# A change to a kernel

A Trainium2 kernel in raw Bass. Each change is traced through the code before it is run; then its result is given, and at the end why.

## The inputs

From the reference program:

~~~python
kernel_name = 'mk_flamingo_gated_d2_seqx_r8_2fed6c'
~~~

The reference program's inputs, by name, type and shape:

~~~text
x: float32 [8, 128, 256]
ctx_2048: float32 [8, 128, 256]
g_xattn: float32 [2]
g_ffn: float32 [2]
L0_xattn_ssm_kernel: float32 [16, 256]
L0_xattn_D: float32 [16]
L0_ffn_w_gate: float32 [256, 8]
L0_ffn_w_gate_up: float32 [8, 256, 256]
L0_ffn_w_down: float32 [8, 128, 256]
L0_ffn_w_sh_gate_up: float32 [256, 1024]
L0_ffn_w_sh_down: float32 [512, 256]
L1_ffn_w_router: float32 [256, 32]
L1_ffn_corr_bias: float32 [32]
L1_ffn_gate_w: float32 [32, 256, 176]
L1_ffn_up_w: float32 [32, 256, 176]
L1_ffn_down_w: float32 [32, 176, 256]
L1_ffn_sh_gate_w: float32 [256, 352]
L1_ffn_sh_up_w: float32 [256, 352]
L1_ffn_sh_down_w: float32 [352, 256]
~~~

## The kernel

This version passes the check below. Parts that the changes do not touch are left out, as marked.

~~~python
from contextlib import ExitStack
import numpy as np
import concourse.bass as bass
from concourse import mybir
from concourse.alu_op_type import AluOpType as ALU
F32 = mybir.dt.float32
F32R = mybir.dt.float32r
BF16 = mybir.dt.bfloat16
U32 = mybir.dt.uint32
ACT = mybir.ActivationFunctionType
AX = mybir.AxisListType
P = 128
B, S, D = 8, 128, 256
T = B * S
KT = D // P
HALF = 512
NHALF = T // HALF
HB = HALF // S
A_HEADS, A_HD = 16, 8
C_HEADS, C_HD = 16, 16
# ... lines 21 to 26 stand in the diff
LOWEST = -3.0e38
EXPERTS = [8, 32]
TOPK = [2, 6]
GROUPS, GSIZE, TOPG = 8, 4, 4
HID = [128, 176]
SHARED = [4, 3]
# ... lines 33 to 35 left out
GU = 2 * KT * P
WCOLS = GU + D
def build(nc, a, out):
    with ExitStack() as ctx:
        def sb(name, shape, dt=F32):
            return ctx.enter_context(nc.sbuf_tensor(name, shape, dt))
        def sem(name):
            return ctx.enter_context(nc.semaphore(name))
        X = sb("X", [P, B, D])
        xh = sb("xh", [P, B, D])
        xT_hi = sb("xT_hi", [P, KT, T], F32R)
        xT_lo = sb("xT_lo", [P, KT, T], F32R)
        ident = sb("ident", [P, P])
        ident_bf = sb("ident_bf", [P, P], BF16)
        gates = sb("gates", [P, 4])
        tgates = sb("tgates", [P, 4])
        bnst = sb("bnst", [P, B, 6])
        mv = sb("mv", [P, B, 2])
        rstd = sb("rstd", [P, B])
        nt1 = sb("nt1", [P, B])
        nt2 = sb("nt2", [P, B])
        magic = sb("magic", [P, B], U32)
# ... lines 58 to 70 stand in the diff
        w_lo = [sb(f"w_lo{k}", [P, WCOLS], F32R) for k in range(2)]
        ARENA = 15 * 1024
        arena = sb("arena", [P, ARENA])
        at = [0]
        def take(*shape):
            n = int(np.prod(shape))
            v = arena[:, at[0]:at[0] + n]
            at[0] += n
            assert at[0] <= ARENA, at[0]
            if len(shape) == 1:
                return v
# ... lines 82 to 89 stand in the diff
        oA = take(KT * B, S)
        at[0] = 0
        sg = take(T)
        hh = take(T)
# ... lines 94 to 101 stand in the diff
        gmask = take(B, GROUPS)
        at[0] = 0
        Sm = [take(HQ, S) for _ in range(2)]
        Pm = [[take(HQ, S) for _ in range(NQ)] for _ in range(2)]
        PTs = [take(HQ, S) for _ in range(2)]
        qc = [take(KT, S) for _ in range(2)]
        xr = [take(D) for _ in range(2)]
        mx = [take(HQ) for _ in range(2)]
        oC = take(C_HEADS, C_HD)
        rC = [take(C_HEADS) for _ in range(2)]
        psum = ctx.enter_context(nc.psum_tensor("psum", [P, 8, HALF], F32))
# ... lines 113 to 119 stand in the diff
        norm_ready = sem("norm_ready")
# ... lines 121 to 160 stand in the diff
                for t in range(KT):
                    sp.dma_start(KBD[rows, :, t, h, :], a["ctx_T"][t, rows]).then_inc(in_kbd, 16)
            def expert_loads(n):
                q, R = L[n], ROUTED[n]
                def weights(t, k):
                    sp.wait_ge(q["wlo_d"], t + 1)
                    sp.dma_start(w_raw[:, k, :], a[f"w{n}"][t + 2]).then_inc(w_in[n][k], 16)
# ... lines 168 to 178 left out
                if n == 0:
                    sp.dma_start(comb_dram[0], combT[0:EXPERTS[0], :]).then_inc(q["comb_out"], 16)
                else:
                    rep = HID[1] // CHUNK
# ... lines 183 to 192 stand in the diff
                        t = 2 * i + (SHARED[n] + k)
                        weights(t, (SHARED[n] + k) % 2)
                        sp.wait_ge(q["sc_done"], 4 * i + 2 * (k + 1))
# ... lines 196 to 201 left out
            for q in range(B // 2):
                sp.wait_ge(x_new, 8 + q + 1)
                sp.dma_start(out[2 * q:2 * q + 2].rearrange("b s d -> s b d"), X[:, 2 * q:2 * q + 2, :]).then_inc(out_done, 16)
# ... lines 205 to 227 stand in the diff
                    pool.wait_ge(conv_done, h - 1)
                src = kT3[:, :, bass.ds(h * A_HD, A_HD)]
                pool.tensor_tensor(kv[k], src.unsqueeze(3).broadcast_to([P, KT * B, A_HD, A_HD]),
                                   src.unsqueeze(2).broadcast_to([P, KT * B, A_HD, A_HD]), ALU.mult).then_inc(kv_ready, 1)
            pool.wait_ge(in_kT, 16)
            for k in range(2):
                key_value(k, k, True)
# ... lines 235 to 253 stand in the diff
                    act.wait_ge(w_in[n][k], 16 * (t // 2 + 1) if landed is None else landed)
                    if not (isinstance(t, int) and t < 2):
                        act.wait_ge(q["gu_done"], 2 * t - 2)
                    act.copy(w_hi[k][:, :GU], w_raw[:, k, :GU]).then_inc(q["whi_gu"], 1)
                def step(t, k, landed=None, last=False):
                    if not last:
                        split_gu(t + 1, 1 - k, landed)
                    if not (isinstance(t, int) and t < 2):
                        act.wait_ge(q["down_done"], t - 1)
                    act.copy(w_hi[k][:, GU:], w_raw[:, k, GU:]).then_inc(q["whi_d"], 1)
                    for h in range(NHALF):
                        act.wait_ge(q["gu_done"], 2 * t + (h + 1))
                        act.activation(sg[:, h * HALF:(h + 1) * HALF], bank[2 * h], ACT.Silu).then_inc(q["silu_done"], 1)
                    for h in range(NHALF):
# ... lines 268 to 277 stand in the diff
                    act.activation(rt[1][:, :, 0:E], rt[0][:, :, 0:E], ACT.Exp).then_inc(q["router_act"], 1)
                else:
# ... lines 280 to 300 stand in the diff
                act.wait_ge(q_T, b + 1)
                act.copy(qc[k], bank[6][:, 0:D].rearrange("p (t s) -> p t s", t=KT)).then_inc(q_out, 1)
            def exponentials(b, k, j):
                act.wait_ge(sm_ready, NQ * b + (j + 1))
# ... lines 305 to 326 left out
        def _(dve):
            class Chain:
                def __init__(self):
                    self.n = 0
                def add(self, ins):
                    ins.then_inc(dve_step, 1)
                    self.n += 1
                def wait(self):
                    dve.wait_ge(dve_step, self.n)
                def link(self, ins):
                    self.add(ins)
                    self.wait()
            chain = Chain()
            link = chain.link
# ... lines 341 to 426 stand in the diff
                link(dve.tensor_reduce(rs[0], logits, AX.X, ALU.max))
                dve.tensor_tensor(rt[0][:, :, 0:E], logits, over(rs[0], E), ALU.subtract).then_inc(q["router_in"], 1)
            def route0(q):
                E, K = EXPERTS[0], TOPK[0]
                e, p, sel, c = (rt[k][:, :, 0:E] for k in (1, 2, 3, 4))
# ... lines 432 to 435 left out
                top_mask(p, E, K, sel)
                link(dve.tensor_tensor(c, p, sel, ALU.mult))
# ... lines 438 to 446 stand in the diff
                hi2, lo2 = (rt[k].rearrange("p b e -> p (b e)")[:, 0:B * GROUPS * 2] for k in (4, 5))
                chain.add(dve.tensor_tensor(hi2, pair[:, :, 0], pair[:, :, 1], ALU.max))
                chain.add(dve.tensor_tensor(lo2, pair[:, :, 0], pair[:, :, 1], ALU.min))
                chain.wait()
# ... lines 451 to 460 left out
                fill = rt[4].rearrange("p b e -> p (b e)")[:, 0:B * GROUPS]
                gm = gmask.rearrange("p b g -> p (b g)")
                link(dve.tensor_scalar(fill, gm, 1.0, -LOWEST, ALU.subtract, ALU.mult))
# ... lines 464 to 470 stand in the diff
                def split_gu(t, k):
                    dve.wait_ge(q["whi_gu"], t + 1)
                    dve.tensor_tensor(w_lo[k][:, :GU], w_raw[:, k, :GU], w_hi[k][:, :GU].bitcast(F32),
                                      ALU.subtract).then_inc(q["wlo_gu"], 1)
                def step(t, k, r=None, last=False):
# ... lines 476 to 480 left out
                    for h in range(NHALF):
# ... lines 482 to 486 left out
                            dve.tensor_tensor(hh[:, cols], sg[:, cols], bank[2 * h + 1], ALU.mult).then_inc(q["h_done"], 1)
                        else:
                            index, slot, landed = r
                            if h == 0:
                                dve.wait_ge(c_in[n][slot], landed)
                            dve.tensor_tensor(hh[:, cols], sg[:, cols], cb[slot][:, cols], ALU.mult).then_inc(q["sc_done"], 1)
                            dve.wait_ge(q["sc_done"], 2 * index + (h + 1))
                            dve.tensor_tensor(hh[:, cols], hh[:, cols], bank[2 * h + 1], ALU.mult).then_inc(q["h_done"], 1)
                    for h in range(NHALF):
                        cols = slice(h * HALF, (h + 1) * HALF)
# ... lines 497 to 525 stand in the diff
            def less_maximum(b, j, first=False):
                scores = bank[j].rearrange("p (h s) -> p h s", h=HQ)
                dve.wait_ge(s_ready, NQ * b + (j + 1))
# ... lines 529 to 533 left out
            def add_heads(b):
                o = bank[7][:, 0:C_HEADS * (C_HD + 1)].rearrange("p (h c) -> p h c", h=C_HEADS)
                dve.wait_ge(pv_ready, b + 1)
                dve.reciprocal(rC[0], o[:, :, C_HD]).then_inc(o_out, 1)
                dve.wait_ge(o_out, 4 * b + 1)
                dve.tensor_scalar(rC[1], rC[0], tgates[:, 1:2], None, ALU.mult).then_inc(o_out, 1)
                dve.wait_ge(o_out, 4 * b + 2)
                dve.tensor_tensor(oC, o[:, :, 0:C_HD], over(rC[1], C_HD), ALU.mult).then_inc(o_out, 1)
# ... lines 542 to 561 stand in the diff
                    attend(2 * i + (1 + k), (1 + k) % 2)
# ... lines 563 to 600 stand in the diff
                    for t in range(KT):
                        c = (b % 2) * D + t * P
                        mm = pe.transpose(bank[q][:, c:c + P], oA[:, t * B + b, :], ident[:])
# ... lines 604 to 614 stand in the diff
                        for g in range(2):
                            m = 0
                            for c in range(KT):
                                w = slice((g * KT + c) * P, (g * KT + c + 1) * P)
                                for wp, xp in ((w_hi[k], xT_hi), (w_hi[k], xT_lo), (w_lo[k], xT_hi)):
                                    mm = pe.matmul(bank[2 * h + g], wp[:, w], xp[:, c, x], start=m == 0, stop=m == 3 * KT - 1)
                                    m += 1
                        mm.then_inc(q["gu_done"], 1)
                def down(t, k, first=False, last=False):
                    pe.wait_ge(q["wlo_d"], t + 1)
                    for h in range(NHALF):
                        pe.wait_ge(q["hlo_done"], 2 * t + (h + 1))
                        x = slice(h * HALF, (h + 1) * HALF)
                        for c in range(KT):
                            w = slice(GU + c * P, GU + (c + 1) * P)
# ... lines 630 to 660 stand in the diff
                    for k in range(2):
                        gate_up(2 * i + (S0 + k), (S0 + k) % 2)
                        down(2 * i + (S0 + k - 1), (S0 + k - 1) % 2)
                for t in range(N - 2, N):
                    gate_up(t, t % 2)
# ... lines 666 to 673 stand in the diff
                            mm = pe.transpose(bank[p][:, c:c + P], yT[:, t, b * S:(b + 1) * S], ident[:])
                    mm.then_inc(q["yT_ready"], 1)
            experts(0, 1, 1)
            def queries(b, k):
# ... lines 678 to 680 left out
                for t in range(KT):
                    mm = pe.transpose(bank[6][:, t * S:(t + 1) * S], xr[k][:, t * P:(t + 1) * P], ident[:])
                mm.then_inc(q_T, 1)
            def scores(b, k, j, first=False):
                if j == 0:
                    pe.wait_ge(q_out, b + 1)
                if not first:
                    pe.wait_ge(sm_ready, NQ * b + (j + 1 - NQ))
                t, h = j // (NQ // KT), HQ * (j % (NQ // KT))
# ... lines 690 to 695 stand in the diff
                        scores(b + 1, 1 - k, j)
                    pe.wait_ge(exp_done, NQ * b + (j + 1))
                    if not (first and j < 2):
                        pe.wait_ge(pt_out, NQ * b + (j - 1))
                    for h in range(HQ):
                        mm = pe.transpose(bank[4 + j % 2][:, h * S:(h + 1) * S], Pm[k][j][:, h, :], ident[:])
# ... lines 702 to 717 stand in the diff
            for j in range(NQ):
                scores(0, 0, j, first=True)
            attend(0, 0, first=True)
            with pe.Fori(0, 2) as i:
                for k in range(2):
                    attend(2 * i + (1 + k), (1 + k) % 2)
# ... lines 724 to 729 stand in the diff
    g, u = (w.reshape(KT, P, n, P).transpose(2, 1, 0, 3).reshape(n, P, KT * P) for w in (gate, up))
    return np.concatenate([g, u, down.reshape(n, P, D)], axis=2)
def _flat(w):
    return w.transpose(1, 0, 2).reshape(D, -1)
def _lay_out(i):
    pad = SHARED[1] * P - i["L1_ffn_sh_gate_w"].shape[1]
# ... lines 736 to 738 left out
    ctx_v = np.ones((S, B, C_HEADS, C_HD + 1), np.float32)
    ctx_v[..., :C_HD] = i["ctx_2048"].transpose(1, 0, 2).reshape(S, B, C_HEADS, C_HD)
    return {
        "x": i["x"],
# ... lines 743 to 749 stand in the diff
        "wr1": i["L1_ffn_w_router"].reshape(KT, P, -1).transpose(1, 0, 2),
        "bias1": i["L1_ffn_corr_bias"],
# ... lines 752 to 771 left out
~~~

## The check

Each version is built for the chip and then run in the instruction-level simulator with its race detector on. The run must end, and the outputs must be finite and agree with the reference within bounds. A version can fail by a data race, a semaphore race, a deadlock, NaN or inf, wrong values, a read of memory that it has not written, or a refusal by the build. The simulator fills memory that was never written with NaN and refuses most reads of bytes that still belong to an earlier tile. The race detector takes semaphore waits and drains, with what follows from them, as order. Queue order serves between TensorE's matmuls and transposes, except in the row-tile case below; on another engine it does not order a compute instruction's write after an earlier compute instruction's read, whatever the distance. It also counts as data races, when nothing orders them, two engines on one PSUM bank and 32-partition quadrant, reads included; two matmuls from different row tiles of one tiling mode into one bank and quadrant; and two Pool instructions in which different Q7 cores both read or both write the same 16 partitions, the cores being counted from each operand's start partition. A wait on an engine's compute instruction covers its earlier compute instructions. Most reads of SBUF or PSUM bytes last written under another tensor's name are refused, padding included.

## Change 1, to the kernel above

~~~diff
--- before.py
+++ after.py
@@ -21,6 +21,7 @@
 TH = P // C_HD
 HQ = 4
 NQ = C_HEADS // HQ
+TOEP = 4
 EPS = 1e-5
 RSQRT_MAGIC = 0x5F3759DF
 MASK = -10000.0 * C_HD ** 0.5
@@ -58,13 +59,11 @@
         V = sb("V", [P, B, C_HEADS, C_HD + 1])
         KBD = sb("KBD", [P, B, KT, TH, S])
         cmask = sb("cmask", [P, HQ, S], BF16)
-        anti = sb("anti", [P, D])
-        skipD = sb("skipD", [P, A_HEADS])
+        lag_rows = sb("lag_rows", [A_HEADS, P + D])
+        skip = sb("skip", [A_HEADS, 1])
         w_raw = sb("w_raw", [P, 2, WCOLS])
         bias1 = sb("bias1", [P, EXPERTS[1]])
         wr = [sb(f"wr{n}", [P, KT, EXPERTS[n]]) for n in range(2)]
-        wr_hi = [sb(f"wr_hi{n}", [P, KT, EXPERTS[n]], F32R) for n in range(2)]
-        wr_lo = [sb(f"wr_lo{n}", [P, KT, EXPERTS[n]], F32R) for n in range(2)]
         h_hi = [sb(f"h_hi{k}", [P, T], F32R) for k in range(2)]
         h_lo = [sb(f"h_lo{k}", [P, T], F32R) for k in range(2)]
         w_hi = [sb(f"w_hi{k}", [P, WCOLS], F32R) for k in range(2)]
@@ -82,8 +81,7 @@
             names = "abcd"[:len(shape)]
             return v.rearrange(f"p ({' '.join(names)}) -> p {' '.join(names)}", **dict(zip(names, shape)))
         kT = take(KT, B, S)
-        toep = take(A_HEADS, D)
-        toepD = [take(D) for _ in range(2)]
+        toep = [take(D) for _ in range(TOEP)]
         kv = [take(KT * B, A_HD, A_HD) for _ in range(2)]
         prod = [take(KT * B, A_HD, A_HD) for _ in range(2)]
         qT = take(KT, T)
@@ -94,8 +92,12 @@
         cb = [take(T) for _ in range(2)]
         combT = take(T)
         yT = take(KT, T)
+        xT = take(KT, T)
         rt = [take(B, EXPERTS[1]) for _ in range(8)]
-        scan = [take(B, 16 + EXPERTS[1]) for _ in range(2)]
+        half_words = take(5, B, 16 + EXPERTS[1]).rearrange("p n b e -> p (n b e)").bitcast(BF16)
+        counts = half_words.rearrange("p (n b e) -> p n b e", n=10, b=B)
+        scan = [counts[:, n, :, :] for n in range(2)]
+        ties, picked = counts[:, 2, :, 0:EXPERTS[1]], counts[:, 3, :, 0:EXPERTS[1]]
         top8 = take(B, 8)
         rs = [take(B) for _ in range(3)]
         comb = take(B, EXPERTS[1])
@@ -113,7 +115,8 @@
         bank = [psum[:, k, :] for k in range(8)]
         in_x, in_kT, in_V, in_gates, in_small, in_kbd = (sem(n) for n in
             ("in_x", "in_kT", "in_V", "in_gates", "in_small", "in_kbd"))
-        in_toep = [sem(f"in_toep{k}") for k in range(2)]
+        in_lags, lags_ready, lags_out = sem("in_lags"), sem("lags_ready"), sem("lags_out")
+        in_toep = [sem(f"in_toep{k}") for k in range(TOEP)]
         pool_const, pool_kbd0, pool_v1 = sem("pool_const"), sem("pool_kbd0"), sem("pool_v1")
         dve_step = sem("dve_step")
         act_gates = sem("act_gates")
@@ -121,40 +124,46 @@
         xt_ready = sem("xt_ready")
         xt_out = sem("xt_out")
         xlo_ready = sem("xlo_ready")
-        wr_hi_done, wr_lo_done = sem("wr_hi_done"), sem("wr_lo_done")
-        kv_ready, toepD_ready, conv_done, prod_ready, conv_out = (sem(n) for n in
-            ("kv_ready", "toepD_ready", "conv_done", "prod_ready", "conv_out"))
+        kv_ready, conv_done, prod_ready, conv_out = (sem(n) for n in
+            ("kv_ready", "conv_done", "prod_ready", "conv_out"))
         oT_ready = sem("oT_ready")
         x_new = sem("x_new")
         names = ("logits", "logits_kept", "router_in", "router_act", "comb_ready", "comb_T", "comb_copied",
                  "comb_out", "whi_gu", "whi_d", "wlo_gu", "wlo_d", "gu_done", "down_done", "silu_done",
-                 "sc_done", "h_done", "hhi_done", "hlo_done", "y_copied", "yT_ready")
+                 "sc_done", "h_done", "hhi_done", "hlo_done", "y_bank", "y_copied", "yT_ready", "x_full")
         L = [{name: sem(f"{name}{n}") for name in names} for n in range(2)]
         w_in = [[sem(f"w_in{n}_{k}") for k in range(2)] for n in range(2)]
         c_in = [[sem(f"c_in{n}_{k}") for k in range(2)] for n in range(2)]
         (xr_ready, q_T, q_out, s_ready, mx_ready, sm_ready, exp_done, pt_ready, pt_out, pv_ready, o_out) = (
             sem(n) for n in ("xr_ready", "q_T", "q_out", "s_ready", "mx_ready", "sm_ready", "exp_done",
                              "pt_ready", "pt_out", "pv_ready", "o_out"))
+        c_stats = sem("c_stats")
         out_done = sem("out_done")
         comb_dram = [nc.dram_tensor("comb_rows0", (EXPERTS[0], T), F32, kind="Internal").ap(),
                      nc.dram_tensor("comb_rows1", (ROUTED[1] * P // CHUNK, T), F32, kind="Internal").ap()]
+        lag_dram = nc.dram_tensor("lag_rows_dram", (A_HEADS, P + D), F32, kind="Internal").ap()
         def over(ap, *shape):
             return ap.unsqueeze(len(ap.shape)).broadcast_to([*ap.shape, shape[0]])
-        NORMS_AHEAD = [0, B, 2 * B]
+        XBANK = [[2, 3], [5, 6]]
         routed_pairs = [ROUTED[n] // 2 for n in range(2)]
         block = ctx.enter_context(nc.Block())
         @block.sync
         def _(sp):
+            sp.dma_start(lag_rows[:, P:], a["lags"]).then_inc(in_lags, 16)
+            sp.dma_start(skip[:], a["skip"].unsqueeze(1)).then_inc(in_lags, 16)
             sp.dma_start(kT, a["ctx_T_rev"]).then_inc(in_kT, 16)
-            toep_src = a["lags"]
-            def toeplitz(h0, n):
-                return bass.AP(toep_src.tensor, toep_src.offset + h0 * (P + D) + 1, [[1, P], [P + D, n], [1, D]])
-            sp.dma_start(toep[:, 0:2, :], toeplitz(0, 2)).then_inc(in_toep[0], 16)
-            sp.dma_start(X[:], a["x"].rearrange("b s d -> s b d")).then_inc(in_x, 16)
-            sp.dma_start(toep[:, 2:, :], toeplitz(2, A_HEADS - 2)).then_inc(in_toep[1], 16)
-            for k in range(2):
-                sp.dma_start(w_raw[:, k, :], a["w0"][k]).then_inc(w_in[0][k], 16)
-            sp.dma_start(V[:], a["ctx_v"]).then_inc(in_V, 16)
+            sp.wait_ge(lags_ready, 2)
+            sp.dma_start(lag_dram, lag_rows[:]).then_inc(lags_out, 16)
+            sp.wait_ge(lags_out, 16)
+            toeplitz = bass.AP(lag_dram.tensor, lag_dram.offset + 1, [[1, P], [P + D, A_HEADS], [1, D]])
+            def load_toep(h, k):
+                sp.dma_start(toep[k], toeplitz[:, bass.ds(h, 1), :].rearrange("p o l -> p (o l)")).then_inc(in_toep[k], 16)
+            for k in range(TOEP):
+                load_toep(k, k)
+            with sp.Fori(1, A_HEADS // TOEP) as i:
+                for k in range(TOEP):
+                    sp.wait_ge(conv_done, TOEP * i + (k + 1 - TOEP))
+                    load_toep(TOEP * i + k, k)
             sp.wait_ge(pool_kbd0, 1)
             for h in range(TH):
                 rows = slice(h * C_HD, (h + 1) * C_HD)
@@ -183,10 +192,11 @@
                     sp.dma_start(comb_dram[1].rearrange("(e c) t -> e c t", c=rep),
                                  combT[0:EXPERTS[1], :].unsqueeze(1).broadcast_to([EXPERTS[1], rep, T])
                                  ).then_inc(q["comb_out"], 16)
+                weights(2, 0)
                 sp.wait_ge(q["comb_out"], 16)
                 for k in range(2):
                     combine(k, k)
-                for t in range(2, SHARED[n]):
+                for t in range(3, SHARED[n]):
                     weights(t, t % 2)
                 with sp.Fori(0, routed_pairs[n] - 1) as i:
                     for k in range(2):
@@ -205,23 +215,12 @@
             sp.wait_ge(out_done, 16 * (B // 2))
         @block.gpsimd
         def _(pool):
-            pool.memset(ident[:], 0.0).then_inc(pool_const, 1)
-            pool.memset(ident_bf[:], 0.0).then_inc(pool_const, 1)
-            pool.memset(anti[:], 0.0).then_inc(pool_const, 1)
-            pool.memset(cmask[:], 0.0).then_inc(pool_const, 1)
-            pool.wait_ge(pool_const, 4)
-            pool.affine_select(out=anti[:], in_=anti[:], compare_op=ALU.not_equal, fill=1.0,
-                               base=-(P - 1), pattern=[[1, D]], channel_multiplier=1).then_inc(pool_const, 1)
-            for m in (ident, ident_bf):
+            def diagonal(m, n):
+                pool.memset(m[:], 0.0).then_inc(pool_const, 1)
+                pool.wait_ge(pool_const, n)
                 pool.affine_select(out=m[:], in_=m[:], compare_op=ALU.not_equal, fill=1.0,
                                    base=0, pattern=[[-1, P]], channel_multiplier=1).then_inc(pool_const, 1)
-            pool.affine_select(out=cmask[:], in_=cmask[:], compare_op=ALU.is_ge, fill=MASK,
-                               base=0, pattern=[[0, HQ], [-1, S]], channel_multiplier=1).then_inc(pool_const, 1)
-            pool.dma_start(gates[:], a["gates"].unsqueeze(0).broadcast_to([P, 4])).then_inc(in_gates, 16)
-            pool.dma_start(skipD[:], a["skip"].unsqueeze(0).broadcast_to([P, A_HEADS])).then_inc(in_gates, 16)
-            pool.dma_start(bias1[:], a["bias1"].unsqueeze(0).broadcast_to([P, EXPERTS[1]])).then_inc(in_small, 16)
-            for n in range(2):
-                pool.dma_start(wr[n][:], a[f"wr{n}"]).then_inc(in_small, 16)
+            diagonal(ident, 1)
             kT3 = kT.rearrange("p t b s -> p (t b) s")
             def key_value(h, k, first):
                 if not first:
@@ -235,19 +234,31 @@
             with pool.Fori(1, A_HEADS // 2) as i:
                 for k in range(2):
                     key_value(2 * i + k, k, False)
+            diagonal(ident_bf, 3)
+            pool.memset(cmask[:], 0.0).then_inc(pool_const, 1)
+            pool.wait_ge(pool_const, 5)
+            pool.affine_select(out=cmask[:], in_=cmask[:], compare_op=ALU.is_ge, fill=MASK,
+                               base=0, pattern=[[0, HQ], [-1, S]], channel_multiplier=1).then_inc(pool_const, 1)
             pool.memset(KBD[:], 0.0).then_inc(pool_kbd0, 1)
             pool.wait_ge(in_V, 16)
             pool.memset(V[:, :, :, C_HD:], 1.0).then_inc(pool_v1, 1)
         @block.scalar
         def _(act):
-            act.wait_ge(in_gates, 32)
+            for h in range(NHALF):
+                act.dma_start(X[:, h * HB:(h + 1) * HB, :],
+                              a["x"][h * HB:(h + 1) * HB].rearrange("b s d -> s b d")).then_inc(in_x, 16)
+            act.dma_start(gates[:], a["gates"].unsqueeze(0).broadcast_to([P, 4])).then_inc(in_gates, 16)
+            for k in range(2):
+                act.dma_start(w_raw[:, k, :], a["w0"][k]).then_inc(w_in[0][k], 16)
+            for n in range(2):
+                act.dma_start(wr[n][:], a[f"wr{n}"]).then_inc(in_small, 16)
+            act.dma_start(bias1[:], a["bias1"].unsqueeze(0).broadcast_to([P, EXPERTS[1]])).then_inc(in_small, 16)
+            act.dma_start(V[:], a["ctx_v"]).then_inc(in_V, 16)
+            act.wait_ge(in_gates, 16)
             act.activation(tgates[:], gates[:], ACT.Tanh).then_inc(act_gates, 1)
             for n, (h, t) in enumerate((h, t) for h in range(2) for t in range(KT)):
                 act.wait_ge(xt_ready, n + 1)
                 act.copy(qT[:, t, h * HALF:(h + 1) * HALF], bank[2 * t + h]).then_inc(xt_out, 1)
-            act.wait_ge(in_small, 48)
-            for n in range(2):
-                act.copy(wr_hi[n][:], wr[n][:]).then_inc(wr_hi_done, 1)
             def experts(n, transposed):
                 q, S0, N = L[n], SHARED[n], NT[n]
                 def split_gu(t, k, landed=None):
@@ -268,10 +279,13 @@
                         cols = slice(h * HALF, (h + 1) * HALF)
                         act.wait_ge(q["h_done"], 2 * t + (h + 1))
                         act.copy(h_hi[k][:, cols], hh[:, cols]).then_inc(q["hhi_done"], 1)
-                for m, (h, t) in enumerate((h, t) for h in range(2) for t in range(KT)):
+                split_gu(0, 0)
+                halves = [(m, h, t) for m, (h, t) in enumerate((h, t) for h in range(NHALF) for t in range(KT))]
+                for m, h, t in halves:
                     act.wait_ge(xt_ready, 4 * transposed + m + 1)
-                    act.copy(xT_hi[:, t, h * HALF:(h + 1) * HALF], bank[2 * t + h]).then_inc(xt_out, 1)
-                split_gu(0, 0)
+                    act.copy(xT_hi[:, t, h * HALF:(h + 1) * HALF], bank[XBANK[h][t]]).then_inc(xt_out, 1)
+                for m, h, t in halves:
+                    act.copy(xT[:, t, h * HALF:(h + 1) * HALF], bank[XBANK[h][t]]).then_inc(q["x_full"], 1)
                 E = EXPERTS[n]
                 if n == 0:
                     act.wait_ge(q["router_in"], 1)
@@ -280,21 +294,21 @@
                     act.wait_ge(q["logits"], 1)
                     act.activation(rt[1][:, :, 0:E], bank[4][:, 0:B * E].rearrange("p (b e) -> p b e", b=B),
                                    ACT.Sigmoid).then_inc(q["logits_kept"], 1)
-                for t in range(2):
+                for t in range(3):
                     step(t, t % 2)
                 for h in range(NHALF):
                     act.wait_ge(q["comb_T"], h + 1)
                     act.copy(combT[0:E, h * HALF:(h + 1) * HALF], bank[h][0:E, :]).then_inc(q["comb_copied"], 1)
-                for t in range(2, S0):
+                for t in range(3, S0):
                     step(t, t % 2)
                 with act.Fori(0, routed_pairs[n] - 1) as i:
                     for k in range(2):
                         step(2 * i + (S0 + k), (S0 + k) % 2, 16 * i + 16 * ((S0 + k + 1) // 2 + 1))
                 step(N - 2, N % 2)
                 step(N - 1, (N - 1) % 2, last=True)
-                for t in range(KT):
-                    for h in range(NHALF):
-                        act.wait_ge(q["down_done"], N)
+                for h in range(NHALF):
+                    for t in range(KT):
+                        act.wait_ge(q["y_bank"], KT * h + t + 1)
                         act.copy(yT[:, t, h * HALF:(h + 1) * HALF], bank[4 + 2 * t + h]).then_inc(q["y_copied"], 1)
             experts(0, 1)
             def queries(b, k):
@@ -341,86 +355,85 @@
             link(dve.memset(magic[:], RSQRT_MAGIC + 1))
             def statistics():
                 for b in range(B):
-                    chain.add(dve.bn_stats(bnst[:, b, :], X[:, b, :]))
-                chain.wait()
-                for b in range(B):
                     chain.add(dve.bn_aggr(mv[:, b, :], bnst[:, b, :]))
                 chain.wait()
                 link(dve.tensor_scalar(nt2[:], mv[:, :, 1], EPS, None, ALU.add))
                 link(dve.tensor_scalar(nt1[:].bitcast(U32), nt2[:].bitcast(U32), 1, 0xFFFFFFFF,
                                        ALU.logical_shift_right, ALU.bitwise_xor))
                 link(dve.tensor_tensor(rstd[:].bitcast(U32), nt1[:].bitcast(U32), magic[:], ALU.add))
-                for _ in range(4):
+                for _ in range(3):
                     link(dve.scalar_tensor_tensor(out=nt1[:], in0=rstd[:], scalar=-0.5, in1=rstd[:], op0=ALU.mult, op1=ALU.mult))
                     link(dve.tensor_tensor(nt1[:], nt1[:], nt2[:], ALU.mult))
                     link(dve.scalar_tensor_tensor(out=rstd[:], in0=nt1[:], scalar=1.5, in1=rstd[:], op0=ALU.add, op1=ALU.mult))
-            def layer_norm():
-                statistics()
-                for b in range(B):
+            def batch_statistics(b):
+                chain.add(dve.bn_stats(bnst[:, b, :], X[:, b, :]))
+            def norm_rows(b0, b1):
+                for b in range(b0, b1):
                     dve.tensor_scalar(xh[:, b, :], X[:, b, :], mv[:, b, 0:1], rstd[:, b:b + 1],
                                       ALU.subtract, ALU.mult).then_inc(norm_ready, 1)
-            def lag_zero(h, k, first):
+            q3 = qT.rearrange("p t (b s) -> p (t b) s", b=B)
+            def weigh(h, k, first=False):
+                dve.wait_ge(conv_done, h + 1)
                 if not first:
-                    dve.wait_ge(conv_done, h - 1)
-                dve.scalar_tensor_tensor(out=toepD[k], in0=anti[:], scalar=skipD[:, bass.ds(h, 1)], in1=toep[:, bass.ds(h, 1), :].rearrange("p o d -> p (o d)"),
-                                         op0=ALU.mult, op1=ALU.add).then_inc(toepD_ready, 1)
-            q3 = qT.rearrange("p t (b s) -> p (t b) s", b=B)
-            def contract(h, k):
-                dve.wait_ge(conv_done, h + 1)
+                    dve.wait_ge(conv_out, h - 1)
                 y = psum[:, 4 + 2 * k:6 + 2 * k, :].rearrange("p t (b j i) -> p (t b) j i", b=B, j=A_HD)
                 q = q3[:, :, bass.ds(h * A_HD, A_HD)].unsqueeze(2).broadcast_to([P, KT * B, A_HD, A_HD])
                 dve.tensor_tensor(prod[k], y, q, ALU.mult).then_inc(prod_ready, 1)
+            def reduce(h, k):
                 dve.wait_ge(prod_ready, h + 1)
                 dve.tensor_reduce(oA[:, :, bass.ds(h * A_HD, A_HD)], prod[k], AX.X, ALU.add).then_inc(conv_out, 1)
-            dve.wait_ge(in_toep[0], 16)
-            dve.wait_ge(in_gates, 32)
-            dve.wait_ge(pool_const, 8)
+            dve.memset(lag_rows[:, 0:P], 0.0).then_inc(lags_ready, 1)
+            dve.wait_ge(in_lags, 32)
+            dve.tensor_tensor(lag_rows[:, P:P + 1], lag_rows[:, P:P + 1], skip[:], ALU.add).then_inc(lags_ready, 1)
+            for b in range(B):
+                if b % HB == 0:
+                    dve.wait_ge(in_x, 16 * (b // HB + 1))
+                batch_statistics(b)
+            chain.wait()
+            statistics()
+            norm_rows(0, B)
+            dve.wait_ge(xt_out, 4)
             for k in range(2):
-                lag_zero(k, k, True)
-            dve.wait_ge(in_x, 16)
-            layer_norm()
-            dve.wait_ge(in_toep[1], 16)
-            dve.wait_ge(xt_out, 4)
+                weigh(k, k, first=True)
+            reduce(0, 0)
             with dve.Fori(0, A_HEADS // 2 - 1) as i:
                 for k in range(2):
-                    contract(2 * i + k, k)
-                    lag_zero(2 * i + (k + 2), k, False)
-            for k in range(2):
-                contract(A_HEADS - 2 + k, k)
-            dve.wait_ge(act_gates, 1)
-            def add_banks(ready, gate):
+                    weigh(2 * i + (2 + k), k)
+                    reduce(2 * i + (1 + k), 1 - k)
+            reduce(A_HEADS - 1, 1)
+            def add_banks(ready, gate, before):
                 for q in range(B // 2):
                     dve.wait_ge(ready, q + 1)
-                    dve.scalar_tensor_tensor(out=X[:, 2 * q:2 * q + 2, :].rearrange("p b d -> p (b d)"), in0=bank[q],
-                                             scalar=tgates[:, gate:gate + 1],
-                                             in1=X[:, 2 * q:2 * q + 2, :].rearrange("p b d -> p (b d)"),
+                    rows = X[:, 2 * q:2 * q + 2, :].rearrange("p b d -> p (b d)")
+                    dve.scalar_tensor_tensor(out=rows, in0=bank[q], scalar=tgates[:, gate:gate + 1], in1=rows,
                                              op0=ALU.mult, op1=ALU.add).then_inc(x_new, 1)
-            add_banks(oT_ready, 0)
-            dve.wait_ge(x_new, 4)
-            dve.wait_ge(wr_hi_done, 2)
-            for n in range(2):
-                dve.tensor_tensor(wr_lo[n][:], wr[n][:], wr_hi[n][:].bitcast(F32), ALU.subtract).then_inc(wr_lo_done, 1)
+                    if before < 8:
+                        dve.wait_ge(x_new, before + q + 1)
+                        for b in (2 * q, 2 * q + 1):
+                            batch_statistics(b)
+                chain.wait()
             def top_mask(v, E, K, sel):
                 for b in range(B):
                     chain.add(dve.max(out=top8[:, b, :], in_=v[:, b, :]))
                 chain.wait()
                 kth = top8[:, :, K - 1:K].broadcast_to([P, B, E])
-                eq = rt[7][:, :, 0:E]
-                chain.add(dve.tensor_tensor(sel, v, kth, ALU.is_gt))
-                chain.add(dve.tensor_tensor(eq, v, kth, ALU.is_equal))
+                above, tied = picked[:, :, 0:E], ties[:, :, 0:E]
+                chain.add(dve.tensor_tensor(above, v, kth, ALU.is_gt))
+                chain.add(dve.tensor_tensor(tied, v, kth, ALU.is_equal))
                 chain.wait()
-                chain.add(dve.tensor_reduce(rs[0], sel, AX.X, ALU.add))
-                chain.add(dve.tensor_copy(scan[0][:, :, 16:16 + E], eq))
+                chain.add(dve.tensor_reduce(rs[0], above, AX.X, ALU.add))
+                cur, shift = 0, 1
+                first = scan[0][:, :, 16:16 + E]
+                chain.add(dve.tensor_copy(first, tied))
                 chain.wait()
-                link(dve.tensor_scalar(rs[1], rs[0], -1.0, float(K), ALU.mult, ALU.add))
-                cur, shift = 0, 1
+                chain.add(dve.tensor_scalar(rs[1], rs[0], -1.0, float(K), ALU.mult, ALU.add))
                 while shift < E:
                     link(dve.tensor_tensor(scan[1 - cur][:, :, 16:16 + E], scan[cur][:, :, 16:16 + E],
                                            scan[cur][:, :, 16 - shift:16 - shift + E], ALU.add))
                     cur, shift = 1 - cur, 2 * shift
                 link(dve.tensor_tensor(scan[1 - cur][:, :, 16:16 + E], scan[cur][:, :, 16:16 + E], over(rs[1], E), ALU.is_le))
-                link(dve.tensor_tensor(eq, eq, scan[1 - cur][:, :, 16:16 + E], ALU.mult))
-                link(dve.tensor_tensor(sel, sel, eq, ALU.add))
+                link(dve.tensor_tensor(tied, tied, scan[1 - cur][:, :, 16:16 + E], ALU.mult))
+                link(dve.tensor_tensor(sel, above, tied, ALU.add))
             def softmax_in(q, E):
                 logits = bank[4][:, 0:B * E].rearrange("p (b e) -> p b e", b=B)
                 dve.wait_ge(q["logits"], 1)
@@ -438,9 +451,9 @@
                 link(dve.tensor_reduce(rs[0], c, AX.X, ALU.add))
                 link(dve.reciprocal(rs[1], rs[0]))
                 dve.tensor_tensor(comb[:, :, 0:E], c, over(rs[1], E), ALU.mult).then_inc(q["comb_ready"], 1)
-            def route1(q):
-                E, K = EXPERTS[1], TOPK[1]
-                score, sfc, sel = rt[1], rt[2], rt[3]
+            def groups1(q):
+                E = EXPERTS[1]
+                score, sfc = rt[1], rt[2]
                 dve.wait_ge(q["logits_kept"], 1)
                 link(dve.tensor_tensor(sfc, score, bias1[:].unsqueeze(1).broadcast_to([P, B, E]), ALU.add))
                 pair = sfc.rearrange("p b (x y) -> p (b x) y", y=2)
@@ -464,7 +477,9 @@
                 s4 = sfc.rearrange("p b (g e) -> p (b g) e", e=GSIZE)
                 link(dve.tensor_tensor(s4, s4, over(gm, GSIZE), ALU.mult))
                 link(dve.tensor_tensor(s4, s4, over(fill, GSIZE), ALU.add))
-                top_mask(sfc, E, K, sel)
+            def route1(q):
+                score, sfc, sel = rt[1], rt[2], rt[3]
+                top_mask(sfc, EXPERTS[1], TOPK[1], sel)
                 dve.tensor_tensor(comb, score, sel, ALU.mult).then_inc(q["comb_ready"], 1)
             def experts(n, transposed):
                 q, S0, N = L[n], SHARED[n], NT[n]
@@ -497,29 +512,42 @@
                         dve.wait_ge(q["hhi_done"], 2 * t + (h + 1))
                         dve.tensor_tensor(h_lo[k][:, cols], hh[:, cols], h_hi[k][:, cols].bitcast(F32),
                                           ALU.subtract).then_inc(q["hlo_done"], 1)
-                for m, (h, t) in enumerate((h, t) for h in range(2) for t in range(KT)):
-                    cols = slice(h * HALF, (h + 1) * HALF)
-                    dve.wait_ge(xt_out, 4 * transposed + m + 1)
-                    dve.tensor_tensor(xT_lo[:, t, cols], bank[2 * t + h], xT_hi[:, t, cols].bitcast(F32),
-                                      ALU.subtract).then_inc(xlo_ready, 1)
-                split_gu(0, 0)
-                for s in scan:
-                    chain.add(dve.memset(s[:, :, 0:16], 0.0))
+                def low(h):
+                    for t in range(KT):
+                        cols = slice(h * HALF, (h + 1) * HALF)
+                        dve.wait_ge(xt_out, 4 * transposed + KT * h + t + 1)
+                        dve.tensor_tensor(xT_lo[:, t, cols], bank[XBANK[h][t]], xT_hi[:, t, cols].bitcast(F32),
+                                          ALU.subtract).then_inc(xlo_ready, 1)
+                statistics()
+                norm_rows(0, 6)
+                low(0)
+                norm_rows(6, B)
+                low(1)
                 if n == 0:
                     softmax_in(q, EXPERTS[0])
+                else:
+                    groups1(q)
                 step(0, 0)
+                step(1, 1)
                 (route0 if n == 0 else route1)(q)
-                for t in range(1, S0):
+                for t in range(2, S0):
                     step(t, t % 2)
                 with dve.Fori(0, routed_pairs[n] - 1) as i:
                     for k in range(2):
                         step(2 * i + (S0 + k), (S0 + k) % 2, (2 * i + k, k, 16 * i + 16))
                 for k in range(2):
                     step(N - 2 + k, (N + k) % 2, (ROUTED[n] - 2 + k, k, 16 * routed_pairs[n]), last=k == 1)
-            layer_norm()
+            def split_first(n):
+                dve.wait_ge(L[n]["whi_gu"], 1)
+                dve.tensor_tensor(w_lo[0][:, :GU], w_raw[:, 0, :GU], w_hi[0][:, :GU].bitcast(F32),
+                                  ALU.subtract).then_inc(L[n]["wlo_gu"], 1)
+            split_first(0)
+            for c in counts[:, 0, :, 0:16], counts[:, 1, :, 0:16]:
+                chain.add(dve.memset(c, 0.0))
+            dve.wait_ge(act_gates, 1)
+            add_banks(oT_ready, 0, 0)
             experts(0, 1)
-            add_banks(L[0]["yT_ready"], 2)
-            dve.wait_ge(x_new, 8)
+            add_banks(L[0]["yT_ready"], 2, 4)
             def normed(b, k):
                 dve.tensor_scalar(xr[k], X[:, bass.ds(b, 1), :].rearrange("p o d -> p (o d)"), mv[:, bass.ds(b, 1), 0:1].rearrange("p o c -> p (o c)"), rstd[:, bass.ds(b, 1)],
                                   ALU.subtract, ALU.mult).then_inc(xr_ready, 1)
@@ -542,20 +570,22 @@
                 dve.wait_ge(o_out, 4 * b + 3)
                 xb = X[:, bass.ds(b, 1), :].rearrange("p o d -> p (o d)")
                 dve.tensor_tensor(xb, xb, oC.rearrange("p h c -> p (h c)"), ALU.add).then_inc(o_out, 1)
+                dve.wait_ge(o_out, 4 * b + 4)
+                dve.bn_stats(bnst[:, bass.ds(b, 1), :].rearrange("p o c -> p (o c)"), xb).then_inc(c_stats, 1)
             statistics()
             for b in range(2):
                 normed(b, b)
             for j in range(NQ):
                 less_maximum(0, j, first=True)
             def attend(b, k, first=False, last=False, ahead=True):
-                if not first:
-                    add_heads(b - 1)
                 if ahead:
                     dve.wait_ge(q_out, b + 1)
                     normed(b + 2, k)
-                if not last:
-                    for j in range(NQ):
+                for j in range(NQ):
+                    if not last:
                         less_maximum(b + 1, j)
+                    if j == 0 and not first:
+                        add_heads(b - 1)
             attend(0, 0, first=True)
             with dve.Fori(0, 2) as i:
                 for k in range(2):
@@ -563,38 +593,43 @@
             attend(5, 1)
             attend(6, 0, ahead=False)
             attend(7, 1, last=True, ahead=False)
+            split_first(1)
+            for c in counts[:, 0, :, 0:16], counts[:, 1, :, 0:16]:
+                chain.add(dve.memset(c, 0.0))
             add_heads(7)
-            dve.wait_ge(o_out, 4 * B)
-            layer_norm()
+            dve.wait_ge(c_stats, B)
             experts(1, 2)
-            add_banks(L[1]["yT_ready"], 3)
+            add_banks(L[1]["yT_ready"], 3, 8)
         @block.tensor
         def _(pe):
-            def transpose_norm(n):
+            def transpose_norm(n, banks):
                 for h in range(NHALF):
                     for t in range(KT):
                         for b in range(h * HB, (h + 1) * HB):
                             pe.wait_ge(norm_ready, B * n + b + 1)
                             c = (b - h * HB) * S
-                            mm = pe.transpose(bank[2 * t + h][:, c:c + S], xh[:, b, t * P:(t + 1) * P], ident[:])
+                            mm = pe.transpose(bank[banks[h][t]][:, c:c + S], xh[:, b, t * P:(t + 1) * P], ident[:])
                         mm.then_inc(xt_ready, 1)
-            def convolve(h, k, first):
+            def convolve(h, slot, landed, first=False):
+                k = slot % 2
                 pe.wait_ge(kv_ready, h + 1)
-                pe.wait_ge(toepD_ready, h + 1)
+                pe.wait_ge(in_toep[slot], landed)
                 if not first:
                     pe.wait_ge(prod_ready, h - 1)
-                near, far = toepD[k][:, 0:P], toepD[k][:, P:D]
+                near, far = toep[slot][:, 0:P], toep[slot][:, P:D]
                 kv0, kv1 = (kv[k][:, t * B:(t + 1) * B].rearrange("p b j i -> p (b j i)") for t in range(KT))
                 pe.matmul(bank[4 + 2 * k], near, kv0, start=True, stop=True)
                 pe.matmul(bank[5 + 2 * k], far, kv0, start=True, stop=False)
                 pe.matmul(bank[5 + 2 * k], near, kv1, start=False, stop=True).then_inc(conv_done, 1)
             for k in range(2):
-                convolve(k, k, True)
-            pe.wait_ge(pool_const, 8)
-            transpose_norm(0)
-            with pe.Fori(1, A_HEADS // 2) as i:
-                for k in range(2):
-                    convolve(2 * i + k, k, False)
+                convolve(k, k, 16, first=True)
+            pe.wait_ge(pool_const, 2)
+            transpose_norm(0, [[0, 2], [1, 3]])
+            for k in range(2, TOEP):
+                convolve(k, k, 16)
+            with pe.Fori(1, A_HEADS // TOEP) as i:
+                for k in range(TOEP):
+                    convolve(TOEP * i + k, k, 16 * i + 16)
             pe.wait_ge(conv_out, A_HEADS)
             for q in range(B // 2):
                 for b in (2 * q, 2 * q + 1):
@@ -604,11 +639,13 @@
                 mm.then_inc(oT_ready, 1)
             def experts(n, norm, transposed):
                 q, S0, N, E = L[n], SHARED[n], NT[n], EXPERTS[n]
-                transpose_norm(norm)
-                def gate_up(t, k, first=False, half0_after=None):
+                transpose_norm(norm, XBANK)
+                def gate_up(t, k, first=False):
                     pe.wait_ge(q["wlo_gu"], t + 1)
                     for h in range(NHALF):
-                        if not first:
+                        if first:
+                            pe.wait_ge(xlo_ready, 4 * (transposed - 1) + KT * (h + 1))
+                        else:
                             pe.wait_ge(q["silu_done"], 2 * t + (h - 1))
                             pe.wait_ge(q["h_done"], 2 * t + (h - 1))
                         x = slice(h * HALF, (h + 1) * HALF)
@@ -630,31 +667,33 @@
                             for m, (wp, hp) in enumerate(((w_hi[k], h_hi[k]), (w_hi[k], h_lo[k]), (w_lo[k], h_hi[k]))):
                                 mm = pe.matmul(bank[4 + 2 * c + h], wp[:, w], hp[:, x], start=first and m == 0,
                                                stop=last and m == 2, skip_group_check=True)
-                    mm.then_inc(q["down_done"], 1)
-                pe.wait_ge(xlo_ready, 4 * (transposed - 1) + 4)
-                pe.wait_ge(wr_lo_done, 2)
+                            if last:
+                                mm.then_inc(q["y_bank"], 1)
+                    if not last:
+                        mm.then_inc(q["down_done"], 1)
+                pe.wait_ge(in_small, 48)
                 for b in range(B):
-                    m = 0
+                    pe.wait_ge(q["x_full"], KT * (b // HB + 1))
                     for c in range(KT):
-                        for xp, wp in ((xT_hi, wr_hi[n]), (xT_hi, wr_lo[n]), (xT_lo, wr_hi[n])):
-                            mm = pe.matmul(bank[4][:, b * E:(b + 1) * E], xp[:, c, b * S:(b + 1) * S], wp[:, c, :],
-                                           start=m == 0, stop=m == 3 * KT - 1)
-                            m += 1
+                        mm = pe.matmul(bank[4][:, b * E:(b + 1) * E], xT[:, c, b * S:(b + 1) * S], wr[n][:, c, :],
+                                       start=c == 0, stop=c == KT - 1)
                 mm.then_inc(q["logits"], 1)
                 gate_up(0, 0, first=True)
                 gate_up(1, 1)
                 pe.wait_ge(q["router_in" if n == 0 else "logits_kept"], 1)
                 down(0, 0, first=True)
+                gate_up(2, 0)
+                down(1, 1)
                 pe.wait_ge(q["comb_ready"], 1)
-                pe.wait_ge(q["silu_done"], 3)
-                pe.wait_ge(q["h_done"], 3)
+                pe.wait_ge(q["silu_done"], 5)
+                pe.wait_ge(q["h_done"], 5)
                 for h in range(NHALF):
                     for b in range(h * HB, (h + 1) * HB):
                         c = (b - h * HB) * S
                         mm = pe.transpose(bank[h][0:E, c:c + S], comb[:, b, 0:E], ident[:])
                     mm.then_inc(q["comb_T"], 1)
                 pe.wait_ge(q["comb_copied"], 2)
-                for t in range(2, S0):
+                for t in range(3, S0):
                     gate_up(t, t % 2)
                     down(t - 1, (t - 1) % 2)
                 with pe.Fori(0, routed_pairs[n] - 1) as i:
@@ -666,8 +705,7 @@
                     down(t - 1, (t - 1) % 2)
                 down(N - 1, (N - 1) % 2, last=True)
                 for p in range(B // 2):
-                    if p == 0:
-                        pe.wait_ge(q["y_copied"], KT * NHALF)
+                    pe.wait_ge(q["y_copied"], KT * (2 * p // HB + 1))
                     for b in (2 * p, 2 * p + 1):
                         for t in range(KT):
                             c = (b % 2) * D + t * P
@@ -690,6 +728,17 @@
                 pe.matmul(bank[j], ident_bf[:], cmask[:].rearrange("p h s -> p (h s)"), start=True, stop=False)
                 pe.matmul(bank[j], qc[k][:, t, :], KBD[:, bass.ds(b, 1), t, h:h + HQ, :].rearrange("p o h s -> p (o h s)"),
                           start=False, stop=True).then_inc(s_ready, 1)
+            def values(b, j, wait_out=True):
+                pe.wait_ge(pt_out, NQ * b + (j + 1))
+                if j == 0 and wait_out:
+                    pe.wait_ge(o_out, 4 * b - 1)
+                for h in range(HQ):
+                    head = HQ * j + h
+                    c = head * (C_HD + 1)
+                    mm = pe.matmul(bank[7][:, c:c + C_HD + 1], PTs[j % 2][:, h, :],
+                                   V[:, bass.ds(b, 1), head, :].rearrange("p o c -> p (o c)"), start=True, stop=True)
+                if j == NQ - 1:
+                    mm.then_inc(pv_ready, 1)
             def attend(b, k, first=False, last=False, ahead=True):
                 for j in range(NQ):
                     if not last:
@@ -702,16 +751,12 @@
                     mm.then_inc(pt_ready, 1)
                     if j == 1 and ahead:
                         queries(b + 2, k)
-                    pe.wait_ge(pt_out, NQ * b + (j + 1))
-                    if j == 0 and not first:
-                        pe.wait_ge(o_out, 4 * b - 1)
-                    for h in range(HQ):
-                        head = HQ * j + h
-                        c = head * (C_HD + 1)
-                        mm = pe.matmul(bank[7][:, c:c + C_HD + 1], PTs[j % 2][:, h, :],
-                                       V[:, bass.ds(b, 1), head, :].rearrange("p o c -> p (o c)"), start=True, stop=True)
-                mm.then_inc(pv_ready, 1)
+                    if j > 0:
+                        values(b, j - 1, wait_out=not first)
+                    elif not first:
+                        values(b - 1, NQ - 1)
             pe.wait_ge(pool_v1, 1)
+            pe.wait_ge(pool_const, 6)
             pe.wait_ge(in_kbd, 16 * TH * KT)
             for b in range(2):
                 queries(b, b)
@@ -724,6 +769,7 @@
             attend(5, 1)
             attend(6, 0, ahead=False)
             attend(7, 1, last=True, ahead=False)
+            values(7, NQ - 1)
             experts(1, 2, 2)
 def _pack(gate, up, down):
     n = gate.shape[1] // P
@@ -743,7 +789,7 @@
         "ctx_T": ctx_T,
         "ctx_T_rev": ctx_T[:, ::-1].transpose(1, 0, 2, 3),
         "ctx_v": ctx_v,
-        "lags": np.pad(i["L0_xattn_ssm_kernel"], ((0, 0), (P, 0))),
+        "lags": i["L0_xattn_ssm_kernel"],
         "skip": i["L0_xattn_D"],
         "gates": np.concatenate([i["g_xattn"], i["g_ffn"]]),
         "wr0": i["L0_ffn_w_gate"].reshape(KT, P, -1).transpose(1, 0, 2),
~~~

### Trace

1. Hunks in diff order.
 - Constants and buffers: `TOEP`; `anti`, `skipD`, `wr_hi`, `wr_lo` go; `lag_rows`, `skip` come.
 - Arena: four `toep` slots, new `xT`, BF16 `counts`/`scan`/`ties`/`picked`.
 - Semaphores: `in_lags`, `lags_ready`, `lags_out`, `y_bank`, `x_full`, `c_stats`; `XBANK = [[2, 3], [5, 6]]`.
 - SP: lag rows bounce through DRAM, per-head `toep` loads; `weights(2, 0)` earlier.
 - Pool: masks reordered. ACT queue: X in two halves on `in_x`, plus other loads.
 - ACT experts: `split_gu(0, 0)` earlier, second copy of the banks into `xT`, three steps before combT, `y_bank` waits.
 - DVE: statistics per batch, `weigh`/`reduce` pipeline, `low(h)` between `norm_rows`, `split_first`, later `add_heads`.
 - PE: unsplit router matmuls, `values` one trip late, earlier `gate_up(2)`, `y_bank`.
 - Host: unpadded lags.

2. Arena layout. Phase 1 is kT 0-2048, toep to 3072, kv to 5120, prod to 7168, qT to 9216, oA to 11264 words. Phase 2 is sg, hh, cb to 4096, combT to 5120, yT to 7168, xT to 9216, rt to 11264, `half_words` 5*8*48 = 1920 words to 13184, and top8, rs, comb and gmask end at 13592, below 15360. Could the early memset of `counts[:, 0:2, :, 0:16]` hit live oA? It starts at 11264, exactly past oA, and phase 3 ends near 7464, so no.

3. Lag rows. DVE zeroes `lag_rows[:, 0:P]`, waits `in_lags` 32 for both DMAs in full, adds skip at column P, and raises `lags_ready` to 2. SP waits 2, stores, waits `lags_out` 16, then loads. Slot 0 is reloaded for head 4 after `conv_done` 1 (4*1+0+1-4), and slot 3 for head 15 after `conv_done` 12, which is head 11. PE waits `in_toep[slot]` 16*i+16, ending at 64. Each slot has its own semaphore and one load in flight, so it closes.

4. Convolution pipeline. `weigh(h)` overwrites `prod[k]` after `conv_out` >= h-1, meaning head h-2 is reduced. `reduce(h)` waits `prod_ready` h+1. The loop runs weigh(2) reduce(1) up to weigh(15) reduce(14), then reduce(15). PE refills banks 4+2k and 5+2k for head h after `prod_ready` h-1. Balanced.

5. Experts schedule. PE runs gate_up 0, 1, down 0, gate_up 2, down 1, then waits `comb_ready`, `silu_done` 5 and `h_done` 5. gate_up(2) asks `wlo_gu` 3 and `silu_done` 3, 4, supplied by steps 0 and 1. DVE routes, then step 2 gives `h_done` 5. Those two counts free banks 0 and 1, the targets of the comb transposes. Act step 2 needs `down_done` 1, given by down(0). SP's `weights(2, 0)` waits `wlo_d` 3, a shared step that needs no combine rows. With S0 = 3, `range(3, 3)` is empty and the Fori goes on at 3. The place of `weights(1, 1)` is in lines left out; nothing printed contradicts it.

6. Tail of experts. `y_bank` rises h outer, c inner, to 4; ACT waits KT*h+t+1 and reads bank 4+2t+h, the same bank. `down_done` now ends at N-1, while act's highest wait is N-2. The yT transposes wait `y_copied` 2 for p = 0, 1 and 4 for p = 2, 3, matching ACT's new h-outer order.

7. Attention. `values(b, j-1)` follows the transposes of j, so `pt_ready` of j covers values(j-2), the last reader of `PTs[j%2]`. At b = 3, j = 0 PE runs values(2, 3) after `pt_out` 12, giving `pv_ready` 3; DVE `add_heads(2)` waits 3. values(3, 0) waits `o_out` 11, which is past the last bank 7 read for b = 2. The last values(7, 3) stands after the attends and serves `add_heads(7)`. `c_stats` 8 precedes `statistics`. No cycle shows.

8. X halves. Both DMAs add 16 to `in_x`, issued back to back, and DVE waits 16 before batch 0 and 32 before batch 4. Can the 16 be made of increments of both? The Trainium skill's DMA page says that two in-flight DMAs sharing a semaphore can let an early wait pass, and that completion is not FIFO per issuing engine. This is a possible semaphore race, dependent on how completions mix; it stays open.

9. The transposed banks. ACT's first loop waits `xt_ready` 4*transposed+m+1 and copies each bank to `xT_hi`, raising `xt_out`. Its second loop is `act.copy(xT[:, t, ...], bank[XBANK[h][t]]).then_inc(q["x_full"], 1)` with no wait at all. DVE `low(h)` reads the same banks after `xt_out` 4*transposed+KT*h+t+1. Are ACT's second reads ordered against DVE's?

10. Half 0, banks 2 and 3, layer 0. DVE order is norm_rows(0, 6), low(0), norm_rows(6, 8), low(1). ACT reaches the second loop only after `xt_ready` 7 and 8, which PE raises after `norm_ready` 16, and that is incremented after low(0). A wait on an engine's compute instruction covers its earlier compute instructions, so half 0 is ordered.

11. Half 1, banks 5 and 6. DVE reads bank 5 after `xt_out` 7 and bank 6 after `xt_out` 8. ACT, having raised 8, re-reads banks 2 and 3, then 5 and 6. Does any ACT wait follow low(1)? `xlo_ready` is waited on only by PE in gate_up; ACT's next wait is `router_in`, after the loop. Does any DVE wait in low(1) follow `x_full`? Only `xt_out`, raised by the earlier copies. So ACT and DVE reads of bank 5 (and 6), all 128 partitions, are unordered. The Trainium skill's PSUM page has ScalarE read with VectorE read on one bank and quadrant raise a collision, and the check counts reads. The same holds in layer 1.

12. Remaining: the router matmuls take F32 `xT` and `wr` after `x_full` 2 then 4 and `in_small` 48, into bank 4, outside XBANK. The BF16 counts reach at most 32, exact, and the reduce goes to F32 `rs[0]`. Both close.

13. Ranking: the ACT/DVE conflict on banks 5 and 6 lacks an ordering edge on every schedule; the `in_x` wait is a possible fault depending on completion mixing. The forecast is a data race on PSUM banks, with a semaphore race on `in_x` second.

Verdict before the run: it fails with a data race (chance of passing: 6 in 100).

### Result

The version failed with a semaphore race.

~~~text
SemaphoreRace: DVE (I-827) waits for semaphore $100 in_x >= 16, which can be met by Activation (I-324) (incremented it to 16) and also by Activation (I-325) (incremented it to 32): on hardware the wait may pass after either.
~~~

## Why change 1 failed

Another version passed the same check. Against the failing version (the hunks that bear on the fault; 2 others are left out):

~~~diff
--- before.py
+++ after.py
@@ -113,8 +113,9 @@
         rC = [take(C_HEADS) for _ in range(2)]
         psum = ctx.enter_context(nc.psum_tensor("psum", [P, 8, HALF], F32))
         bank = [psum[:, k, :] for k in range(8)]
-        in_x, in_kT, in_V, in_gates, in_small, in_kbd = (sem(n) for n in
-            ("in_x", "in_kT", "in_V", "in_gates", "in_small", "in_kbd"))
+        in_x = [sem(f"in_x{h}") for h in range(NHALF)]
+        in_kT, in_V, in_gates, in_small, in_kbd = (sem(n) for n in
+            ("in_kT", "in_V", "in_gates", "in_small", "in_kbd"))
         in_lags, lags_ready, lags_out = sem("in_lags"), sem("lags_ready"), sem("lags_out")
         in_toep = [sem(f"in_toep{k}") for k in range(TOEP)]
         pool_const, pool_kbd0, pool_v1 = sem("pool_const"), sem("pool_kbd0"), sem("pool_v1")
@@ -246,7 +247,7 @@
         def _(act):
             for h in range(NHALF):
                 act.dma_start(X[:, h * HB:(h + 1) * HB, :],
-                              a["x"][h * HB:(h + 1) * HB].rearrange("b s d -> s b d")).then_inc(in_x, 16)
+                              a["x"][h * HB:(h + 1) * HB].rearrange("b s d -> s b d")).then_inc(in_x[h], 16)
             act.dma_start(gates[:], a["gates"].unsqueeze(0).broadcast_to([P, 4])).then_inc(in_gates, 16)
             for k in range(2):
                 act.dma_start(w_raw[:, k, :], a["w0"][k]).then_inc(w_in[0][k], 16)
@@ -387,7 +390,7 @@
             dve.tensor_tensor(lag_rows[:, P:P + 1], lag_rows[:, P:P + 1], skip[:], ALU.add).then_inc(lags_ready, 1)
             for b in range(B):
                 if b % HB == 0:
-                    dve.wait_ge(in_x, 16 * (b // HB + 1))
+                    dve.wait_ge(in_x[b // HB], 16)
                 batch_statistics(b)
             chain.wait()
             statistics()
~~~

The new ACT-queue loop issues two loads, one per half of X, and both end in `.then_inc(in_x, 16)`. Nothing orders the second after the first's completion. DVE then runs `dve.wait_ge(in_x, 16 * (b // HB + 1))`: 16 at b = 0, 32 at b = 4. The wait for 16 is meant for the first half, but either load, or a mix of their per-engine increments, can supply 16. The message says this of DVE I-827 against Activation I-324 and I-325; matching those two to the halves of X is the reading the code gives. The wait for 32 needs both and is sound. The passing kernel had a single X load on `in_x` and waited 16.

The Trainium skill's DMA page advises one semaphore per in-flight slot, since completions of DMAs sharing one can fill the count.

The repair's lines that remove it are the list `in_x = [sem(f"in_x{h}") ...]`, `.then_inc(in_x[h], 16)` and `dve.wait_ge(in_x[b // HB], 16)`. Each full 16 then means that half has landed, so it is a cure.

A chip could be harmed: the skill page reports stale partitions from this pattern, so `bn_stats` could read X before it lands (not run here).

The trace in hindsight. Step 8 found the fault, quoted the right rule, and left it open as "a possible semaphore race, dependent on how completions mix". Step 13 then ranked it below the bank conflict. The mistake was to weigh it by chance: the check fails a wait that different increments can meet, and two unordered `then_inc(in_x, 16)` against a wait for 16 meet that definition on any schedule. It is also met earlier: `batch_statistics` on X precedes every expert step, while the bank reads of steps 9 to 11 come much later.

Steps 9 to 11 hold as a second unordered pair on banks 5 and 6, which this run did not reach (not run). The hunks printed here do not show how the passing version orders these reads.

Step 10 says that low(0) precedes the sixteenth `norm_ready`; that is right, since norm_rows(6, 8) follows it.

To carry over. When one load is split into several in-flight DMAs, check that each wait for less than the total has its own semaphore, or that the increments it does not count are ordered after it or after those it counts; if not, count it as a certain failure of this check and rank it by how early its wait is reached.
